# A change to a kernel

A Trainium2 kernel in raw Bass. Each change is traced through the code before it is run; then its result is given, and at the end why.

## The inputs

From the reference program:

~~~python
kernel_name = 'mk_gnn_preln_d4_gnn_r32_d1a783'
~~~

The reference program's inputs, by name, type and shape:

~~~text
x: float32 [3125, 64]
src: int32 [53125]
dst: int32 [53125]
edge_attr_32: float32 [53125, 32]
edge_type_3: int32 [53125]
edge_weight: float32 [53125]
edge_weight1: float32 [53125, 1]
L0_gnn_weight: float32 [3, 64, 64]
L0_gnn_w_ih: float32 [192, 64]
L0_gnn_w_hh: float32 [192, 64]
L0_gnn_b_ih: float32 [192]
L0_gnn_b_hh: float32 [192]
L0_gnn_gamma: float32 [64]
L0_gnn_beta: float32 [64]
L1_gnn_W1p: float32 [128, 64]
L1_gnn_b1p: float32 [128]
L1_gnn_W1n: float32 [128, 64]
L1_gnn_b1n: float32 [128]
L1_gnn_W2p: float32 [64, 128]
L1_gnn_b2p: float32 [64]
L1_gnn_W2n: float32 [64, 128]
L1_gnn_b2n: float32 [64]
L2_gnn_w1: float32 [2, 64, 64]
L2_gnn_root1: float32 [64, 64]
L2_gnn_b1: float32 [64]
L2_gnn_w2: float32 [2, 64, 64]
L2_gnn_root2: float32 [64, 64]
L2_gnn_b2: float32 [64]
L3_gnn_W1: float32 [5, 64, 128]
L3_gnn_b1: float32 [5, 128]
L3_gnn_W2: float32 [5, 128, 64]
L3_gnn_b2: float32 [5, 64]
L3_gnn_We1: float32 [5, 32, 64]
L3_gnn_be1: float32 [5, 64]
L3_gnn_We2: float32 [5, 64, 64]
L3_gnn_be2: float32 [5, 64]
L3_gnn_res_w: float32 [5]
L3_gnn_dot_scale: float32 [5]
L3_gnn_ln_g: float32 [5, 64]
L3_gnn_ln_b: float32 [5, 64]
~~~

## The kernel

This version passes the check below. Parts that the changes do not touch are left out, as marked.

~~~python
import concourse.bass as bass
from concourse import mybir
# ... lines 3 to 8 stand in the diff
N, D, E, ED, L3L, REL = 3125, 64, 53125, 32, 5, 3
TP, TB = 125, 25
GE, EJ = 512, 4
G = -(-E // GE)
UN = 4
GP = G + UN
WIN = 64
# ... lines 16 to 21 stand in the diff
C_B1, C_BE1, C_RES, C_DOT, C_END = 1024, 1025, 1026, 1027, 1028
# ... lines 23 to 25 left out
def gnn_kernel(nc, a, out):
    ctx = ExitStack()
    with ctx:
        def sb(name, shape, dt=F32):
            return ctx.enter_context(nc.sbuf_tensor(name, shape, dt))
# ... lines 31 to 36 stand in the diff
        spline_w = sb("spline_w", [128, GP, EJ, 2])
        rel_w = sb("rel_w", [128, GP, EJ, REL])
# ... lines 39 to 41 left out
        src_i = sb("src_i", [128, GP, EJ], I32)
        srcsign_i = sb("srcsign_i", [128, GP, EJ], I32)
# ... lines 44 to 50 left out
        iota = sb("iota", [128, WIN])
        idx = sb("idx", [128, UN, EJ], I32)
        gath = sb("gath", [128, UN, EJ, D])
        onehot = sb("onehot", [128, 2, EJ, WIN])
        msg_w = sb("msg_w", [128, 2, EJ, REL * D + 3])
        msg = sb("msg", [128, 2, EJ, D])
        attr_in = sb("attr_in", [128, UN, EJ * ED])
        attr_t = sb("attr_t", [128, G + 2, 128])
        hid_e = sb("hid_e", [128, 2, 2 * 128])
        x = sb("x", [TP, TB, D])
# ... lines 61 to 78 stand in the diff
        nbias = sb("nbias", [TP, TB])
        var = sb("var", [TP, TB])
        scratch = wide[:, :, :].rearrange("p b c -> p (b c)")
        rz = scratch[:, 0:32 * D].rearrange("p (q b c) -> p q b c", q=2, c=2 * D)
# ... lines 83 to 93 stand in the diff
        m01 = sb("m01", [2 * D, 3 * D])
# ... lines 95 to 106 left out
        b2pn = sb("b2pn", [TP, 2, D])
# ... lines 108 to 114 stand in the diff
            s = ctx.enter_context(nc.semaphore(name))
            sems.append(s)
            return s
        cleared, loads, loads2 = sem("cleared"), sem("loads"), sem("loads2")
        dve_done, act_done, pe_step, ps_read, pool_done = (
# ... lines 120 to 125 stand in the diff
            sem("swh_sum"), sem("swh_ready"), sem("deg_turned"), sem("deg_read"))
        gates_done, rz_ready, pre_ready, cand_ready, hnew_ready, hnew_turned, ht_ready = (
# ... lines 128 to 130 left out
        gathered = [sem(f"gathered{s}") for s in range(UN)]
        attr_loaded = [sem(f"attr_loaded{s}") for s in range(UN)]
        idx_seen, onehot_built, onehot_ready, summed, acc_added = (
            sem("idx_seen"), sem("onehot_built"), sem("onehot_ready"), sem("summed"), sem("acc_added"))
        attr_turned, attr_kept, attr_seen = sem("attr_turned"), sem("attr_kept"), sem("attr_seen")
        hid_biased = sem("hid_biased")
# ... lines 137 to 142 stand in the diff
        def linked(eng, done):
            count = [0]
            def link(ins):
                count[0] += 1
                ins.then_inc(done, 1)
                eng.wait_ge(done, count[0])
            return link
# ... lines 150 to 158 left out
        with nc.Block() as block:
            @block.gpsimd
            def _(pool):
                nc.gpsimd.memset(raw_i[:], 0).then_inc(cleared, 1)
                nc.gpsimd.memset(raw_f[:], 0.0).then_inc(cleared, 1)
                nc.gpsimd.memset(eg_all[:], 0.0).then_inc(cleared, 1)
# ... lines 165 to 188 stand in the diff
                n = 0
                full, tail = (G - 1) * GE, TAIL
# ... lines 191 to 222 left out
            def _(act):
# ... lines 224 to 251 left out
                for c, name in ((C_B2, "b2"), (C_G, "ln_g"), (C_B, "ln_b")):
                    v = a[f"L3_gnn_{name}"]
                    act.dma_start(eg_all[:, :, c:c + D],
                                  v.unsqueeze(0).to_broadcast([128, L3L, D])).then_inc(loads2, 16)
# ... lines 256 to 262 stand in the diff
                    act.dma_start(eg_all[:, :, c:c + 1],
                                  v.unsqueeze(0).unsqueeze(2).to_broadcast([128, L3L, 1])).then_inc(loads2, 16)
# ... lines 265 to 298 left out
        def layer_norm_relu(v, link, src, dst, done):
# ... lines 300 to 305 stand in the diff
            nc.vector.tensor_copy(win_row[:], first_row[:]).then_inc(windows_set, 1)
        table_h = table[0:N, :].rearrange("(p b) c -> p b c", b=TB)
# ... lines 308 to 310 left out
        def node_cols(ap, b):
            return ap[:, b:b + TB * (TP - 1) + 1:TB]
        with nc.Block() as block:
            @block.vector
            def _(v):
# ... lines 316 to 345 left out
                link(nc.vector.tensor_copy(span[:, 0:1], span_row[:, 0:1]))
# ... lines 347 to 353 stand in the diff
                link(nc.vector.tensor_tensor(w_hh[D:D + 1, 0:2, :], w_hh[D:D + 1, 0:2, :], w_ih[D:D + 1, 1:3, :],
# ... lines 355 to 357 left out
            def _(pool):
                pool.wait_ge(targets_local, 1)
                nc.gpsimd.affine_select(out=raw_f[:, 1, :], in_=raw_f[:, 1, :], compare_op=ALU.is_ge, fill=FAR,
                                        base=E - 1, pattern=[[-1, GE]], channel_multiplier=-GE).then_inc(pool_done, 1)
                pool.wait_ge(pool_done, 1)
# ... lines 363 to 396 left out
            def _(act):
# ... lines 398 to 412 left out
                norm_tiles_act(act, x, h, ACT.Relu, h_ready)
# ... lines 414 to 422 stand in the diff
            nc.vector.tensor_scalar(iota[:], iota[:], float(WIN), None, ALU.add).then_inc(windows_set, 1)
            nc.vector.tensor_scalar(win_f[:], win_f[:], float(WIN), float(N), ALU.add, ALU.min).then_inc(windows_set, 1)
# ... lines 425 to 443 stand in the diff
            return nc.vector.tensor_tensor(
                onehot[:, slot], iota[:].unsqueeze(1).to_broadcast([128, EJ, WIN]),
# ... lines 446 to 459 stand in the diff
                        build_onehot(g, slot).then_inc(onehot_ready, 1)
# ... lines 461 to 466 left out
                                                  ).then_inc(onehot_ready, 1)
# ... lines 468 to 477 stand in the diff
                                                    ps[:, s % 2, 0:WIN], op=ALU.add).then_inc(acc_added, 1)
                            if first_layer:
# ... lines 480 to 485 stand in the diff
                def _(act):
                    if first_layer:
                        act.sem_inc(attr_kept, 2)
# ... lines 489 to 495 stand in the diff
                                    m = nc.scalar.activation(msg_w[:, s % 2, j, r * D:(r + 1) * D], gath[:, s, j, :],
                                                             ACT.Copy, scale=w_c[:, s % 2, j, r:r + 1])
                            m.then_inc(msgw_ready, 1)
                            if first_layer:
                                act.wait_ge(attr_turned, g + 1)
                                act.sem_inc(attr_seen, 1)
                                nc.scalar.copy(attr_t[:, bass.ds(g, 1), :].rearrange("p a c -> p (a c)"),
# ... lines 503 to 511 stand in the diff
                                nc.tensor.transpose(ps[:, 2 + s % 2, 0:128], attr_in[:, s, :],
                                                    ident[:, :]).then_inc(attr_turned, 1)
# ... lines 514 to 518 left out
                            if first_layer:
                                for j in range(EJ):
                                    m = nc.tensor.matmul(ps[0:D + 3, s % 2, WIN:2 * WIN],
# ... lines 522 to 561 stand in the diff
                @block.tensor
                def _(pe):
# ... lines 564 to 573 left out
                        m.then_inc(gates_done, 1)
# ... lines 575 to 599 stand in the diff
                @block.scalar
# ... lines 601 to 607 stand in the diff
                    for q, (b0, b1) in enumerate(CG):
# ... lines 609 to 616 left out
                    keep(len(CG) - 1)
# ... lines 618 to 623 stand in the diff
# ... lines 624 to 631 left out
                        link(nc.vector.tensor_tensor(mx, y[:, b0:b1, :], cn, op=ALU.subtract))
# ... lines 633 to 642 stand in the diff
                    sp.dma_start(table_h, h[:]).then_inc(stored, 16)
                    sp.wait_ge(stored, 16)
                @block.gpsimd
# ... lines 646 to 652 stand in the diff
        def start_sums_pe(pe):
            for c, (b0, b1) in enumerate(C4):
                if c >= 2:
                    pe.wait_ge(ps_read, c - 1)
                for b in range(b0, b1):
# ... lines 658 to 663 stand in the diff
                nc.scalar.copy(by_tile(acc01[:, 0:N])[:, b0:b1, :], tiles4(4 + c % 2, b0, b1, 128)).then_inc(ps_read, 1)
        with nc.Block() as block:
            @block.vector
            def _(v):
# ... lines 668 to 690 left out
                v.wait_ge(h_ready, 2)
# ... lines 692 to 697 stand in the diff
# ... lines 698 to 720 left out
            def _(sp):
                sp.wait_ge(tables_ready, 1)
                sp.dma_start(table_h, wide[:, :, 0:D]).then_inc(stored, 16)
                sp.wait_ge(tables_ready, 2)
                sp.dma_start(table_n, wide[:, :, D:2 * D]).then_inc(stored, 16)
                sp.wait_ge(stored, 32)
# ... lines 727 to 729 left out
        with nc.Block() as block:
# ... lines 731 to 769 left out
            def _(act):
                for c, (b0, b1) in enumerate(C4):
                    act.wait_ge(hnew_turned, c + 1)
                    nc.scalar.copy(hid_t[:, b0 * TP:b1 * TP], ps[:, 2 + c % 2, 0:(b1 - b0) * TP]).then_inc(ht_ready, 1)
                start_sums_act(act)
            @block.vector
            def _(v):
# ... lines 777 to 798 left out
                for c, (b0, b1) in enumerate(C4):
# ... lines 800 to 803 left out
                    nc.vector.tensor_scalar(wide[:, b0:b1, :], wide[:, b0:b1, :], 0.0, None, ALU.max).then_inc(h_ready, 1)
                    if c >= 3:
# ... lines 806 to 811 stand in the diff
                sp.wait_ge(deg_read, len(C4))
                sp.dma_start(table_h, wide[:, :, 0:D]).then_inc(stored, 16)
                sp.dma_start(table_n, wide[:, :, D:2 * D]).then_inc(stored, 16)
                sp.wait_ge(stored, 32)
# ... lines 816 to 829 left out
        with nc.Block() as block:
# ... lines 831 to 843 left out
            def _(v):
# ... lines 845 to 852 left out
                v.wait_ge(swh_ready, len(C4))
                link(nc.vector.tensor_tensor(h[:], wide[:, :, 0:D], wide[:, :, D:2 * D], op=ALU.subtract))
# ... lines 855 to 860 stand in the diff
                norm_tiles_act(act, x, h, ACT.Relu, h_ready)
                for c in range(len(C4)):
                    keep_nodes(act, c)
            @block.gpsimd
            def _(pool):
                pool.wait_ge(swh_sum, len(C4))
                nc.gpsimd.memset(acc01[:], 0.0).then_inc(pool_done, 1)
                pool.wait_ge(pool_done, 1)
            @block.sync
            def _(sp):
                sp.wait_ge(h_ready, 2)
                sp.dma_start(table_h, h[:]).then_inc(stored, 16)
# ... lines 873 to 879 stand in the diff
# ... lines 880 to 896 left out
                def _(v):
                    nc.vector.tensor_copy(spl[:], spl_all[:, bass.ds(l, 1), :].rearrange("p a c -> p (a c)")).then_inc(cleared, 1)
                    for c, (b0, b1) in enumerate(C4):
                        v.wait_ge(swh_sum, c + 1)
                        t = ps[0:TP, c % 2, 0:(b1 - b0) * 128].rearrange("p (b k e) -> p b k e", k=2, e=D)
                        nc.vector.tensor_tensor(wide[:, b0:b1, 0:D], t[:, :, 0, :], row_bc(deg[:, b0:b1, 2], D),
                                                op=ALU.mult).then_inc(part_ready, 1)
# ... lines 904 to 909 stand in the diff
                    for c in range(len(C4)):
                        keep_nodes(act, c)
                @block.gpsimd
                def _(pool):
                    pool.wait_ge(swh_sum, len(C4))
                    nc.gpsimd.memset(acc01[:], 0.0).then_inc(pool_done, 1)
                    pool.wait_ge(pool_done, 1)
                @block.sync
                def _(sp):
                    sp.wait_ge(swh_ready, len(C4))
                    sp.dma_start(table_h, h[:]).then_inc(stored, 16)
                    sp.wait_ge(stored, 16)
# ... lines 922 to 924 left out
            def _(v):
                link = linked(v, dve_done)
                link(nc.vector.tensor_tensor(x[:], x[:], h[:], op=ALU.add))
                layer_norm_relu(v, link, x, y, h_ready)
            @block.scalar
            def _(act):
                norm_tiles_act(act, x, y, ACT.Relu, h_ready)
        rejoin()
        with nc.Fori(0, L3L) as l:
            with nc.Block() as block:
# ... lines 935 to 964 left out
                def _(act):
                    keep_nodes(act, 0)
                    for c, (b0, b1) in enumerate(C4):
                        if c + 1 < len(C4):
                            keep_nodes(act, c + 1)
                        act.wait_ge(swh_sum, c + 1)
                        nc.scalar.activation(hid_t[:, b0 * TP:b1 * TP], ps[:, c % 2, 0:(b1 - b0) * TP], ACT.Identity,
                                             bias=eg[:, C_B1:C_B1 + 1]).then_inc(rz_ready, 1)
                @block.vector
                def _(v):
# ... lines 975 to 987 left out
                    for c in range(len(C4)):
                        leaky(c)
# ... lines 990 to 995 stand in the diff
                    pool.wait_ge(pool_done, 1)
                @block.sync
                def _(sp):
                    sp.dma_start(eg[:], eg_dram[bass.ds(l, 1)].rearrange("a p c -> (a p) c")).then_inc(loads, 16)
                    sp.wait_ge(swh_ready, len(C4))
                    sp.dma_start(table_h, h[:]).then_inc(stored, 16)
                    sp.wait_ge(stored, 16)
            rejoin()
            with nc.Fori(0, SPAN):
# ... lines 1005 to 1011 stand in the diff
                            for s in range(2):
                                act.wait_ge(hid_sum, i * 2 + s + 1)
                                nc.scalar.activation(hid_e[:, s, :], ps[:, 2 + s, 0:256], ACT.Identity,
                                                     bias=eg[:, C_BE1:C_BE1 + 1]).then_inc(hid_biased, 1)
                    @block.tensor
                    def _(pe):
                        def hidden(g, s):
                            for k in range(2):
                                m = nc.tensor.matmul(ps[:, 2 + s, 128 * k:128 * k + 128],
                                                     eg[:, C_WE1 + 128 * k:C_WE1 + 128 * k + 128],
                                                     attr_t[:, bass.ds(g, 1), :].rearrange("p a c -> p (a c)"),
# ... lines 1023 to 1044 stand in the diff
                                                         onehot[:, s % 2, j, :], start=(j == 0), stop=(j == EJ - 1))
                                m.then_inc(summed, 1)
                    @block.vector
                    def _(v):
# ... lines 1049 to 1052 left out
                        for s in range(UN):
                            copy_index(src_i, s, s).then_inc(idx_ready[s], 1)
                        build_onehot(0, 0).then_inc(onehot_ready, 1)
# ... lines 1056 to 1075 stand in the diff
                        next_windows(v)
# ... lines 1077 to 1104 left out
                def _(act):
                    norm_tiles_act(act, y, h, ACT.Identity, h_ready)
# ... lines 1107 to 1109 left out
            def _(v):
                nc.vector.tensor_tensor(x[:], x[:], y[:], op=ALU.add).then_inc(h_ready, 1)
            @block.sync
            def _(sp):
                sp.wait_ge(h_ready, 1)
                sp.dma_start(out.rearrange("(p b) c -> p b c", b=TB), x[:]).then_inc(out_done, 16)
                sp.wait_ge(out_done, 16)
# ... lines 1117 to 1130 left out
~~~

## The check

Each version is built for the chip and then run in the instruction-level simulator with its race detector on. The run must end, and the outputs must be finite and agree with the reference within bounds. A version can fail by a data race, a semaphore race, a deadlock, NaN or inf, wrong values, a read of memory that it has not written, or a refusal by the build. The simulator fills memory that was never written with NaN and refuses most reads of bytes that still belong to an earlier tile.

## Change 1, to the kernel above

~~~diff
--- before.py
+++ after.py
@@ -3,6 +3,8 @@
 from contextlib import ExitStack
 F32 = mybir.dt.float32
 I32 = mybir.dt.int32
+BF16 = mybir.dt.bfloat16
+F16 = mybir.dt.float16
 ALU = mybir.AluOpType
 ACT = mybir.ActivationFunctionType
 AX = mybir.AxisListType.X
@@ -16,6 +18,10 @@
 NC = N + WIN
 TAIL = E - (G - 1) * GE
 SPAN_MAX = -(-N // WIN)
+PAIRS = GP // 2
+MID = N // 2
+NEVER = 5000.0
+PARTS = 3
 FAR = 1.0e6
 LN_EPS = BN_EPS = 1e-5
 C_WE1, C_WE2, C_W1, C_W2, C_B2, C_G, C_B, C_BE2 = 0, 256, 384, 512, 576, 640, 704, 768
@@ -31,6 +37,9 @@
         ctx.enter_context(nc.allow_non_contiguous_dma(reason="columns of biases, loaded once"))
         table = nc.dram_tensor("table", (2 * N, D), F32, kind="Internal").ap()
         eg_dram = nc.dram_tensor("eg_dram", (L3L, 128, C_END), F32, kind="Internal").ap()
+        src_rows = nc.dram_tensor("src_rows", (PAIRS, 2 * 128), F16, kind="Internal").ap()
+        sign_rows = nc.dram_tensor("sign_rows", (PAIRS, 2 * 128), F16, kind="Internal").ap()
+        sign_all = nc.dram_tensor("sign_all", (G, 2, 128), F16, kind="Internal").ap()
         first = sb("first", [G, 2])
         last = sb("last", [G, 1])
         dstrel = sb("dstrel", [128, GP, EJ])
@@ -61,18 +70,18 @@
         h = sb("h", [TP, TB, D])
         y = sb("y", [TP, TB, D])
         wide = sb("wide", [TP, TB, 2 * D])
-        hid_t = sb("hid_t", [128, NC])
+        hid_t = sb("hid_t", [128, TB * 128])
         def laid(t, at):
             return t[:, at:at + GP * EJ].rearrange("p (g j) -> p g j", j=EJ)
         src_f = laid(onehot[:, :, :, :].rearrange("p a j w -> p (a j w)"), 0)
         type_f = laid(gath[:, :, :, :].rearrange("p s j c -> p (s j c)"), 0)
         weight = laid(gath[:, :, :, :].rearrange("p s j c -> p (s j c)"), 512)
-        swh_t = hid_t[0:D + 1, :]
         raw_i = msg_w[0:G].rearrange("p a j c -> p (a j c)")[:, 0:3 * GE].bitcast(I32).rearrange("p (k i) -> p k i", i=GE)
         raw_f = hid_t[0:G, 0:5 * GE].rearrange("p (k i) -> p k i", i=GE)
         h_t = sb("h_t", [D + 1, TB, TP])
         acc01 = sb("acc01", [2 * D, NC])
-        acc2 = sb("acc2", [D + 3, NC])
+        acc2_all = sb("acc2", [128, NC])
+        acc2 = acc2_all[0:D + 3, :]
         deg = sb("deg", [TP, TB, 3])
         ndinv = sb("ndinv", [TP, TB])
         mean = sb("mean", [TP, TB])
@@ -83,11 +92,19 @@
         cand = scratch[:, 32 * D:48 * D].rearrange("p (q b c) -> p q b c", q=2, c=D)
         mix = gath[0:TP].rearrange("p s j c -> p (s j c)").rearrange("p (q b c) -> p q b c", q=2, c=D)
         stats = sb("stats", [TP, TB, 6])
+        parts_n = TB * PARTS * D
+        parts = [sb("parts", [TP, TB, PARTS * D], BF16)[:, :, :],
+                 acc2_all[0:TP, 0:parts_n // 2].bitcast(BF16).rearrange("p (b c) -> p b c", b=TB)]
+        src_hot = [t.bitcast(BF16).rearrange("p (b c) -> p b c", b=TB) for t in (scratch[:, :], hid_t[0:TP, :])]
+        src_bc = sb("src_bc", [128, 2, 2 * 128], F16)
+        node_i = sb("node_i", [TP, TB], I32)
+        node_no = sb("node_no", [TP, TB])
+        rows16 = sb("rows16", [G, 3, 128], F16)
+        sign16 = sb("sign16", [G, 128])
         bn6 = sb("bn6", [D, 7, 6])
         bn2 = sb("bn2", [D, 2])
         bnsc = sb("bnsc", [D, 4])
         ident = sb("ident", [128, 128])
-        ones_row = sb("ones_row", [1, 128])
         epsc = sb("epsc", [128, 1])
         wrel = sb("wrel", [D, REL, D])
         wrel_t = sb("wrel_t", [D, REL * D])
@@ -108,7 +125,7 @@
         spl_all = sb("spl_all", [128, 2, S_END])
         spl = sb("spl", [128, S_END])
         eg_all = attr_t[:, :, :].rearrange("p g c -> p (g c)")[:, 0:L3L * C_END].rearrange("p (l c) -> p l c", c=C_END)
-        eg = sb("eg", [128, C_END])
+        eg = acc2_all[:, 0:C_END]
         ps = ctx.enter_context(nc.psum_tensor("ps", [128, 8, 512], F32))
         sems = []
         def sem(name):
@@ -120,6 +137,7 @@
             sem("dve_done"), sem("act_done"), sem("pe_step"), sem("ps_read"), sem("pool_done"))
         norm_ready, windows_set, msgw_ready = sem("norm_ready"), sem("windows_set"), sem("msgw_ready")
         targets_local, weights_turned, bn_ready = sem("targets_local"), sem("weights_turned"), sem("bn_ready")
+        rows16_ready = sem("rows16_ready")
         tables_ready, part_ready = sem("tables_ready"), sem("part_ready")
         stored, h_ready, var_ready, std_ready = sem("stored"), sem("h_ready"), sem("var_ready"), sem("std_ready")
         swh_sum, swh_ready, deg_turned, deg_read = (
@@ -137,6 +155,9 @@
         hid_sum, hid_ready, gate_done, msg_ready = (
             sem("hid_sum"), sem("hid_ready"), sem("gate_done"), sem("msg_ready"))
         out_done = sem("out_done")
+        src_loaded = [sem(f"src_loaded{q}") for q in range(2)]
+        hot_ready, rows_gathered, rows_summed, gate_biased = (
+            sem("hot_ready"), sem("rows_gathered"), sem("rows_summed"), sem("gate_biased"))
         def rejoin():
             nc.multi_engine_barrier(list(mybir.ALL_ENGINES),
                                     sems_to_clear=range(sems[0].num, sems[-1].num + 1))
@@ -165,24 +186,26 @@
                 nc.gpsimd.memset(spl_all[:], 0.0).then_inc(cleared, 1)
                 nc.gpsimd.memset(ident[:], 0.0).then_inc(pool_done, 1)
                 nc.gpsimd.iota(iota_i[:], pattern=[[1, WIN]], base=0, channel_multiplier=0).then_inc(pool_done, 1)
+                nc.gpsimd.iota(node_i[:], pattern=[[1, TB]], base=-MID, channel_multiplier=TB).then_inc(pool_done, 1)
                 nc.gpsimd.memset(attr_t[:, G:G + 2, :], 0.0).then_inc(pool_done, 1)
                 pool.wait_ge(pool_done, 1)
                 nc.gpsimd.affine_select(out=ident[:], in_=ident[:], compare_op=ALU.not_equal, fill=1.0,
                                         base=0, pattern=[[-1, 128]], channel_multiplier=1).then_inc(pool_done, 1)
                 nc.gpsimd.memset(acc01[:], 0.0).then_inc(pool_done, 1)
                 nc.gpsimd.memset(acc2[:], 0.0).then_inc(pool_done, 1)
-                pool.wait_ge(pool_done, 6)
+                pool.wait_ge(pool_done, 7)
             @block.vector
             def _(v):
                 for t in (dstrel, src_f, type_f, weight, h_t, y, spline_w, first_row, w1pn):
                     nc.vector.memset(t[:], 0.0).then_inc(dve_done, 1)
-                nc.vector.memset(ones_row[:], 1.0).then_inc(dve_done, 1)
                 nc.vector.memset(epsc[:], LN_EPS).then_inc(dve_done, 1)
-                v.wait_ge(dve_done, 11)
+                v.wait_ge(dve_done, 10)
                 nc.vector.memset(h_t[D:D + 1, :, :], 1.0).then_inc(dve_done, 1)
-                v.wait_ge(pool_done, 4)
+                v.wait_ge(pool_done, 5)
                 nc.vector.tensor_copy(iota0[:], iota_i[:]).then_inc(dve_done, 1)
-                v.wait_ge(dve_done, 13)
+                nc.vector.tensor_copy(node_no[:], node_i[:]).then_inc(dve_done, 1)
+                nc.vector.memset(src_bc[:], 0.0).then_inc(dve_done, 1)
+                v.wait_ge(dve_done, 14)
             @block.sync
             def _(sp):
                 sp.wait_ge(cleared, 2)
@@ -256,7 +279,8 @@
                     n += 1
                 for j in range(EJ):
                     o = C_BE2 + j * D
-                    act.dma_start(eg_all[0:1, :, o:o + D], a["L3_gnn_be2"].unsqueeze(0)).then_inc(loads2, 16)
+                    act.dma_start(eg_all[:, :, o:o + D],
+                                  a["L3_gnn_be2"].unsqueeze(0).to_broadcast([128, L3L, D])).then_inc(loads2, 16)
                     n += 1
                 for c, name in ((C_RES, "res_w"), (C_DOT, "dot_scale")):
                     v = a[f"L3_gnn_{name}"]
@@ -300,6 +324,12 @@
             node_stats(v, link, src)
             norm_tiles_dve(v, link, src, dst)
             nc.vector.tensor_scalar(dst[:, 0:HALF, :], dst[:, 0:HALF, :], 0.0, None, ALU.max).then_inc(done, 1)
+        def make_parts(v, link, rows, left, out_parts):
+            for k in range(PARTS):
+                part = out_parts[..., k * D:(k + 1) * D]
+                link(nc.vector.tensor_copy(part, rows if k == 0 else left))
+                if k < PARTS - 1:
+                    link(nc.vector.tensor_tensor(left, rows if k == 0 else left, part, op=ALU.subtract))
         def first_windows(v):
             nc.vector.tensor_copy(iota[:], iota0[:]).then_inc(windows_set, 1)
             nc.vector.tensor_copy(win_f[:], first_row[:]).then_inc(windows_set, 1)
@@ -347,7 +377,15 @@
                 link(nc.vector.tensor_scalar(span[:, 0:1], span[:, 0:1], WIN.bit_length() - 1, None,
                                              ALU.logical_shift_right))
                 link(nc.vector.tensor_scalar(span[:, 0:1], span[:, 0:1], 1.0, None, ALU.add))
+                w3 = raw_f[:, 3, :].rearrange("g (p j) -> g j p", j=EJ)[:, EJ - 1, :]
+                s3 = raw_f[:, 0, :].rearrange("g (p j) -> g j p", j=EJ)[:, EJ - 1, :]
+                link(nc.vector.tensor_scalar(rows16[:, 0, :], s3, float(-MID), None, ALU.add))
+                for k, op in ((1, ALU.is_lt), (2, ALU.is_ge)):
+                    link(nc.vector.tensor_scalar(sign16[:], w3, 0.0, NEVER, op, ALU.mult))
+                    link(nc.vector.tensor_tensor(rows16[:, k, :], sign16[:], rows16[:, 0, :], op=ALU.add))
+                v.sem_inc(rows16_ready, 1)
                 layer_norm_relu(v, link, x, h, h_ready)
+                make_parts(v, link, h[:], wide[:, :, 0:D], parts[0])
                 link(nc.vector.tensor_tensor(b1pn[:, 0], b1pn[:, 0], b1pn[:, 1], op=ALU.subtract))
                 link(nc.vector.tensor_tensor(b2pn[:, 0], b2pn[:, 0], b2pn[:, 1], op=ALU.subtract))
                 v.wait_ge(act_done, 3)
@@ -414,9 +452,23 @@
                 act.wait_ge(act_done, 8)
             @block.sync
             def _(sp):
+                sp.wait_ge(rows16_ready, 1)
+                for pair, k, at in ((src_rows, 0, None), (sign_rows, 1, 0), (sign_rows, 2, 1)):
+                    rows = pair[0:G // 2, :].rearrange("m (e p) -> m e p", e=2)
+                    if at is None:
+                        sp.dma_start(rows.rearrange("m e p -> (m e) p"), rows16[:, k, :]).then_inc(stored, 16)
+                    else:
+                        sp.dma_start(sign_all[:, at, :], rows16[:, k, :]).then_inc(stored, 16)
+                sp.wait_ge(stored, 48)
+                sp.dma_start(sign_rows[0:G // 2, :].rearrange("m (k p) -> m k p", k=2),
+                             sign_all.rearrange("(m e) k p -> m e k p", e=2)[:, 1]).then_inc(loads, 16)
+                sp.dma_start(src_rows[G // 2:PAIRS, :], src_rows[0:PAIRS - G // 2, :]).then_inc(loads, 16)
+                sp.wait_ge(loads, 32)
+                sp.dma_start(sign_rows[G // 2:PAIRS, :], sign_rows[0:PAIRS - G // 2, :]).then_inc(loads, 16)
                 sp.wait_ge(h_ready, 2)
                 sp.dma_start(table_h, h[:]).then_inc(stored, 16)
-                sp.wait_ge(stored, 16)
+                sp.wait_ge(loads, 48)
+                sp.wait_ge(stored, 64)
         rejoin()
         SPAN = nc.values_load(span[0:1, 0:1], min_val=1, max_val=SPAN_MAX)
         def next_windows(v):
@@ -425,19 +477,77 @@
             v.wait_ge(windows_set, 2)
             nc.vector.tensor_copy(win_row[:], win_f[:]).then_inc(windows_set, 1)
             v.wait_ge(windows_set, 3)
-        def gather_rows(pool, rows):
+        def on_pe(s, both):
+            return both or s % 2 == 1
+        def gather_rows(pool, rows, both):
             with pool.Fori(0, G // UN) as i:
                 for s in range(UN):
                     pool.wait_ge(idx_ready[s], i + 1)
                     pool.sem_inc(idx_seen, 1)
-                    for j in range(EJ):
+                    for j in range(EJ - on_pe(s, both)):
                         nc.gpsimd.indirect_dma_start(
                             out=gath[:, s, j, :], out_offset=None, in_=table[0:rows, :],
                             in_offset=bass.IndirectOffsetOnAxis(ap=idx[:, s, j:j + 1], axis=0),
                         ).then_inc(gathered[s], 16)
             for s in range(UN):
-                pool.wait_ge(gathered[s], 16 * EJ * (G // UN))
+                pool.wait_ge(gathered[s], 16 * (EJ - on_pe(s, both)) * (G // UN))
             pool.dma_reset(range(gathered[0].num, gathered[-1].num + 1))
+        def rows_here(eng, i, s, both):
+            per_turn = 16 * (EJ - on_pe(s, both))
+            eng.wait_ge(gathered[s], i * per_turn + per_turn)
+            if both:
+                eng.wait_ge(rows_summed, i * UN + s + 1)
+            elif on_pe(s, both):
+                eng.wait_ge(rows_summed, i * 2 + s // 2 + 1)
+        def load_sources(sp, pairs, m, q):
+            row = pairs[bass.ds(m, 1), :].to_broadcast([128, 2 * 128])
+            sp.dma_start(src_bc[:, q, :], row).then_inc(src_loaded[q], 16)
+        def hot_half(q, half, both, signed):
+            c0 = 0 if both or signed else 128
+            for b in range(*((0, 13) if half == 0 else (13, TB))):
+                t = nc.vector.tensor_scalar(src_hot[q][:, b, c0:256], src_bc[0:TP, q, c0:256],
+                                            node_no[:, b:b + 1], None, ALU.is_equal)
+            return t
+        def gather_pe(q, odd, signed, bank):
+            terms = [(k, b) for k in range(1 + signed) for b in range(TB)]
+            for n, (k, b) in enumerate(terms):
+                c0 = k * 128 if signed else odd * 128
+                m = nc.tensor.matmul(ps[:, bank, 0:PARTS * D], src_hot[q][:, b, c0:c0 + 128], parts[k][:, b, :],
+                                     start=(n == 0), stop=(n == len(terms) - 1))
+            m.then_inc(rows_gathered, 1)
+        def sum_parts(slot, bank):
+            return nc.vector.tensor_reduce(gath[:, slot, EJ - 1, :],
+                                           ps[:, bank, 0:PARTS * D].rearrange("p (k c) -> p c k", k=PARTS),
+                                           AX, ALU.add)
+        def step_hot_dve(v, i, s, both, signed):
+            if s % 2 == 0:
+                v.wait_ge(src_loaded[s // 2], i * 16 + 32)
+                hot_half(s // 2, 0, both, signed)
+            else:
+                hot_half(s // 2, 1, both, signed).then_inc(hot_ready, 1)
+        def step_gather_pe(pe, i, s, both, signed):
+            if on_pe(s, both):
+                pe.wait_ge(hot_ready, i * 2 + s // 2 + 2)
+                pe.wait_ge(rows_summed, i * UN + s + 1 if both else i * 2 + s // 2 + 1)
+                gather_pe((s // 2 + 1) % 2, s % 2, signed, 6 + s % 2)
+        def step_sum_dve(v, i, s, both):
+            if on_pe(s, both):
+                v.wait_ge(rows_gathered, i * UN + s + 3 if both else i * 2 + s // 2 + 2)
+                sum_parts((s + 2) % UN, 6 + s % 2).then_inc(rows_summed, 1)
+        def first_hot_dve(v, both, signed):
+            for q in range(2):
+                v.wait_ge(src_loaded[q], 16)
+                hot_half(q, 0, both, signed)
+                hot_half(q, 1, both, signed).then_inc(hot_ready, 1)
+            for g in range(2):
+                if on_pe(g, both):
+                    v.wait_ge(rows_gathered, g + 1 if both else 1)
+                    sum_parts(g, 6 + g).then_inc(rows_summed, 1)
+        def first_gather_pe(pe, both, signed):
+            pe.wait_ge(hot_ready, 1)
+            for g in range(2):
+                if on_pe(g, both):
+                    gather_pe(0, g, signed, 6 + g)
         def group(ap, g):
             return ap[:, bass.ds(g, 1), :].rearrange("p a j -> p (a j)")
         def build_onehot(g, slot):
@@ -446,14 +556,15 @@
                 group(dstrel, g).unsqueeze(2).to_broadcast([128, EJ, WIN]), op=ALU.is_equal)
         def copy_index(index, g, slot):
             return nc.vector.tensor_scalar(idx[:, slot, :], group(index, g), 0.0, None, ALU.add)
-        def weighted_pass(index, weights, R, first_layer):
-            rows = 2 * N if index is srcsign_i else N
+        def weighted_pass(index, weights, R, first_layer, both):
+            signed = index is srcsign_i
+            rows, pairs = (2 * N, sign_rows) if signed else (N, src_rows)
             built = 3 if first_layer else 2
             adds = 2 if first_layer else 1
             with nc.Block(no_gpsimd_drain=True) as block:
                 @block.gpsimd
                 def _(pool):
-                    gather_rows(pool, rows)
+                    gather_rows(pool, rows, both)
                 @block.vector
                 def _(v):
                     def prepare(g, slot):
@@ -468,10 +579,12 @@
                     for s in range(UN):
                         copy_index(index, s, s).then_inc(idx_ready[s], 1)
                     prepare(0, 0)
+                    first_hot_dve(v, both, signed)
                     with v.Fori(0, G // UN) as i:
                         for s in range(UN):
                             g = i * UN + s
                             prepare(g + 1, (s + 1) % 2)
+                            step_hot_dve(v, i, s, both, signed)
                             col = v.value_load(win_row[0:1, bass.ds(g, 1)], min_val=0, max_val=N)
                             v.wait_ge(summed, g + 1)
                             nc.vector.tensor_tensor(acc01[:, bass.ds(col, WIN)], acc01[:, bass.ds(col, WIN)],
@@ -480,6 +593,7 @@
                                 nc.vector.tensor_tensor(acc2[:, bass.ds(col, WIN)], acc2[:, bass.ds(col, WIN)],
                                                         ps[0:D + 3, s % 2, WIN:2 * WIN], op=ALU.add).then_inc(acc_added, 1)
                             copy_index(index, g + UN, s).then_inc(idx_ready[s], 1)
+                            step_sum_dve(v, i, s, both)
                             v.wait_ge(acc_added, adds * g + adds)
                     next_windows(v)
                 @block.scalar
@@ -489,7 +603,7 @@
                     with act.Fori(0, G // UN) as i:
                         for s in range(UN):
                             g = i * UN + s
-                            act.wait_ge(gathered[s], i * (16 * EJ) + 16 * EJ)
+                            rows_here(act, i, s, both)
                             act.wait_ge(onehot_ready, built * g + built)
                             for j in range(EJ):
                                 for r in range(R):
@@ -503,9 +617,11 @@
                                                ps[:, 2 + s % 2, 0:128]).then_inc(attr_kept, 1)
                 @block.tensor
                 def _(pe):
+                    first_gather_pe(pe, both, signed)
                     with pe.Fori(0, G // UN) as i:
                         for s in range(UN):
                             g = i * UN + s
+                            step_gather_pe(pe, i, s, both, signed)
                             if first_layer:
                                 pe.wait_ge(attr_loaded[s], i * 16 + 16)
                                 pe.wait_ge(attr_kept, g + 1)
@@ -522,40 +638,62 @@
                                                          msg_w[:, s % 2, j, 2 * D:3 * D + 3],
                                                          onehot[:, s % 2, j, :], start=(j == 0), stop=(j == EJ - 1))
                             m.then_inc(summed, 1)
-                if first_layer:
-                    @block.sync
-                    def _(sp):
-                        attr = a["edge_attr_32"]
-                        def load(g, s, parts=128):
-                            rows = attr[bass.ds(g * GE, parts * EJ), :]
-                            sp.dma_start(attr_in[0:parts, s, :],
-                                         rows.rearrange("(p j) k -> p (j k)", j=EJ)).then_inc(attr_loaded[s], 16)
+                @block.sync
+                def _(sp):
+                    for q in range(2):
+                        load_sources(sp, pairs, q, q)
+                    if not first_layer:
+                        source_loop(sp, pairs)
+                        return
+                    attr = a["edge_attr_32"]
+                    def load(g, s, parts=128):
+                        rows = attr[bass.ds(g * GE, parts * EJ), :]
+                        sp.dma_start(attr_in[0:parts, s, :],
+                                     rows.rearrange("(p j) k -> p (j k)", j=EJ)).then_inc(attr_loaded[s], 16)
+                    for s in range(UN):
+                        load(s, s)
+                    with sp.Fori(0, G // UN - 2) as i:
                         for s in range(UN):
-                            load(s, s)
-                        with sp.Fori(0, G // UN - 2) as i:
-                            for s in range(UN):
-                                sp.wait_ge(attr_turned, i * UN + s + 1)
-                                load(i * UN + s + UN, s)
-                        for s in range(UN - 1):
-                            sp.wait_ge(attr_turned, G - 2 * UN + s + 1)
-                            load(G - UN + s, s)
-                        sp.wait_ge(attr_turned, G - UN)
-                        whole, rest = TAIL // EJ, TAIL % EJ
-                        if rest:
-                            e0 = E - rest
-                            sp.dma_start(attr_in[whole:whole + 1, UN - 1, 0:rest * ED],
-                                         attr[e0:E, :].rearrange("j k -> (j k)").unsqueeze(0)).then_inc(loads, 16)
-                            sp.wait_ge(loads, 16)
-                        load(G - 1, UN - 1, parts=whole)
+                            sp.wait_ge(attr_turned, i * UN + s + 1)
+                            load(i * UN + s + UN, s)
+                            if s % 2:
+                                next_sources(sp, pairs, i, s // 2)
+                    for s in range(UN - 1):
+                        sp.wait_ge(attr_turned, G - 2 * UN + s + 1)
+                        load(G - UN + s, s)
+                        if s % 2:
+                            next_sources(sp, pairs, G // UN - 2, s // 2)
+                    sp.wait_ge(attr_turned, G - UN)
+                    whole, rest = TAIL // EJ, TAIL % EJ
+                    if rest:
+                        e0 = E - rest
+                        sp.dma_start(attr_in[whole:whole + 1, UN - 1, 0:rest * ED],
+                                     attr[e0:E, :].rearrange("j k -> (j k)").unsqueeze(0)).then_inc(loads, 16)
+                        sp.wait_ge(loads, 16)
+                    load(G - 1, UN - 1, parts=whole)
+                    next_sources(sp, pairs, G // UN - 2, 1)
+                    for q in range(2):
+                        next_sources(sp, pairs, G // UN - 1, q)
+                    for q in range(2):
+                        sp.wait_ge(src_loaded[q], 16 * (G // UN + 1))
             rejoin()
-        def weighted_round(index, weights, R, first_layer=False):
+        def next_sources(sp, pairs, i, q):
+            sp.wait_ge(hot_ready, i * 2 + q + 1)
+            load_sources(sp, pairs, i * 2 + q + 2, q)
+        def source_loop(sp, pairs):
+            with sp.Fori(0, G // UN) as i:
+                for q in range(2):
+                    next_sources(sp, pairs, i, q)
+            for q in range(2):
+                sp.wait_ge(src_loaded[q], 16 * (G // UN + 1))
+        def weighted_round(index, weights, R, first_layer=False, both=False):
             with nc.Fori(0, SPAN):
-                weighted_pass(index, weights, R, first_layer)
+                weighted_pass(index, weights, R, first_layer, both)
         C4 = chunks(TB, 4)
         C8 = chunks(TB, 8)
         def tiles4(bank, b0, b1, parts=D):
             return ps[0:parts, bank, 0:(b1 - b0) * TP].rearrange("p (b n) -> p b n", n=TP)
-        CG = [(0, 7), (7, 13), (13, 19), (19, TB)]
+        CG = [(0, 8), (8, 15), (15, 21), (21, TB)]
         with nc.Fori(0, 2):
             weighted_round(src_i, rel_w, REL, first_layer=True)
             with nc.Block() as block:
@@ -575,25 +713,25 @@
                     def turn(q):
                         pe.wait_ge(hnew_ready, q + 1)
                         b0, b1 = CG[q]
-                        for c in range(2):
+                        for c in range(-(-(b1 - b0) // 4)):
                             for b in range(b0 + 4 * c, min(b1, b0 + 4 * c + 4)):
                                 o = (b - b0 - 4 * c) * TP
                                 m = nc.tensor.transpose(ps[0:D, 4 * (q % 2) + c, o:o + TP], h[:, b, :],
                                                         ident[0:TP, 0:TP])
                             m.then_inc(hnew_turned, 1)
+                    for b in range(TB):
+                        m = nc.tensor.transpose(ps[0:TP, 7, 3 * b:3 * b + 3], node_cols(acc2[D:D + 3], b),
+                                                ident[D:D + 3, D:D + 3])
+                    m.then_inc(deg_turned, 1)
                     for q in range(len(CG)):
+                        if q == 1:
+                            pe.wait_ge(deg_read, 1)
                         if q >= 2:
                             pe.wait_ge(ht_ready, 2 * q - 2)
                         gates(q)
                         if q >= 1:
                             turn(q - 1)
                     turn(len(CG) - 1)
-                    for b in range(TB):
-                        if b == 0:
-                            pe.wait_ge(ht_ready, 2 * len(CG))
-                        m = nc.tensor.transpose(ps[0:TP, 0, 3 * b:3 * b + 3], node_cols(acc2[D:D + 3], b),
-                                                ident[D:D + 3, D:D + 3])
-                    m.then_inc(deg_turned, 1)
                 def gate_bank(q):
                     n = CG[q][1] - CG[q][0]
                     return ps[0:TP, 4 * (q % 2):4 * (q % 2) + 4, :].rearrange("p k (t c) -> p (k t) c", t=2)[:, 0:n, :]
@@ -601,7 +739,7 @@
                 def _(act):
                     def keep(q):
                         b0, b1 = CG[q]
-                        for c in range(2):
+                        for c in range(-(-(b1 - b0) // 4)):
                             act.wait_ge(hnew_turned, 2 * q + c + 1)
                             t0, t1 = b0 + 4 * c, min(b1, b0 + 4 * c + 4)
                             nc.scalar.copy(h_t[0:D, t0:t1, :], tiles4(4 * (q % 2) + c, t0, t1)).then_inc(ht_ready, 1)
@@ -618,6 +756,8 @@
                 @block.vector
                 def _(v):
                     link = linked(v, dve_done)
+                    v.wait_ge(deg_turned, 1)
+                    nc.vector.tensor_copy(deg[:], ps[0:TP, 7, 0:3 * TB].rearrange("p (b k) -> p b k", k=3)).then_inc(deg_read, 1)
                     for q, (b0, b1) in enumerate(CG):
                         n = b1 - b0
                         t = gate_bank(q)
@@ -633,10 +773,9 @@
                         link(nc.vector.tensor_tensor(mx, mx, z_, op=ALU.mult))
                         nc.vector.tensor_tensor(h[:, b0:b1, :], cn, mx, op=ALU.add).then_inc(hnew_ready, 1)
                     v.wait_ge(hnew_ready, len(CG))
+                    make_parts(v, link, h[:], wide[:, :, 0:D], parts[0])
                     link(nc.vector.tensor_copy(y[:], h[:]))
                     first_windows(v)
-                    v.wait_ge(deg_turned, 1)
-                    link(nc.vector.tensor_copy(deg[:], ps[0:TP, 0, 0:3 * TB].rearrange("p (b k) -> p b k", k=3)))
                 @block.sync
                 def _(sp):
                     sp.wait_ge(hnew_ready, len(CG))
@@ -646,7 +785,6 @@
                 def _(pool):
                     pool.wait_ge(gates_done, len(CG))
                     nc.gpsimd.memset(acc01[:], 0.0).then_inc(pool_done, 1)
-                    pool.wait_ge(deg_turned, 1)
                     nc.gpsimd.memset(acc2[:], 0.0).then_inc(pool_done, 1)
                     pool.wait_ge(pool_done, 2)
             rejoin()
@@ -658,6 +796,10 @@
                     t = nc.tensor.transpose(ps[:, 4 + c % 2, (b - b0) * TP:(b - b0 + 1) * TP], wide[:, b, :],
                                             ident[0:TP, 0:TP])
                 t.then_inc(pe_step, 1)
+        def signed_parts(v, link):
+            for k in range(2):
+                make_parts(v, link, wide[:, :, k * D:(k + 1) * D],
+                           hid_t[0:TP, :].rearrange("p (b k c) -> p b k c", b=TB, k=2)[:, :, k, :], parts[k])
         def start_sums_act(act):
             for c, (b0, b1) in enumerate(C4):
                 act.wait_ge(pe_step, c + 1)
@@ -692,6 +834,8 @@
                 for k in range(2):
                     nc.vector.tensor_tensor(wide[:, :, k * D:(k + 1) * D], h[:], row_bc(deg[:, :, k], D),
                                             op=ALU.mult).then_inc(tables_ready, 1)
+                v.wait_ge(tables_ready, 2)
+                signed_parts(v, link)
                 first_windows(v)
             @block.scalar
             def _(act):
@@ -806,6 +950,8 @@
                         next_tables(c - 3)
                 for c in range(len(C4) - 3, len(C4)):
                     next_tables(c)
+                v.wait_ge(deg_read, len(C4))
+                signed_parts(v, linked(v, dve_done))
                 first_windows(v)
             @block.sync
             def _(sp):
@@ -855,6 +1001,8 @@
                 link(nc.vector.tensor_tensor(h[:], h[:], const_bc(b2pn[:, 0]), op=ALU.add))
                 link(nc.vector.scalar_tensor_tensor(flat(x[:]), flat(h[:]), 0.0, flat(x[:]), ALU.max, ALU.add))
                 layer_norm_relu(v, link, x, h, h_ready)
+                v.wait_ge(h_ready, 2)
+                make_parts(v, link, h[:], wide[:, :, 0:D], parts[0])
                 first_windows(v)
             @block.scalar
             def _(act):
@@ -873,7 +1021,7 @@
                 sp.wait_ge(stored, 16)
         rejoin()
         with nc.Fori(0, 2) as l:
-            weighted_round(src_i, spline_w, 2)
+            weighted_round(src_i, spline_w, 2, both=True)
             with nc.Block() as block:
                 @block.tensor
                 def _(pe):
@@ -904,6 +1052,8 @@
                         v.wait_ge(part_ready, c + 1)
                         nc.vector.tensor_tensor(h[:, b0:b1, :], wide[:, b0:b1, 0:D], t[:, :, 1, :],
                                                 op=ALU.add).then_inc(swh_ready, 1)
+                    v.wait_ge(swh_ready, len(C4))
+                    make_parts(v, linked(v, dve_done), h[:], wide[:, :, 0:D], parts[0])
                     first_windows(v)
                 @block.scalar
                 def _(act):
@@ -990,6 +1140,8 @@
                         if c >= 1:
                             table_rows(c - 1)
                     table_rows(len(C4) - 1)
+                    v.wait_ge(swh_ready, len(C4))
+                    make_parts(v, linked(v, dve_done), h[:], wide[:, :, 0:D], parts[0])
                 @block.gpsimd
                 def _(pool):
                     nc.gpsimd.memset(acc01[0:D, :], 0.0).then_inc(pool_done, 1)
@@ -1005,7 +1157,12 @@
                 with nc.Block(no_gpsimd_drain=True) as block:
                     @block.gpsimd
                     def _(pool):
-                        gather_rows(pool, N)
+                        gather_rows(pool, N, False)
+                    @block.sync
+                    def _(sp):
+                        for q in range(2):
+                            load_sources(sp, src_rows, q, q)
+                        source_loop(sp, src_rows)
                     @block.scalar
                     def _(act):
                         with act.Fori(0, (G + 2) // 2) as i:
@@ -1023,22 +1180,22 @@
                                                      start=True, stop=True)
                             m.then_inc(hid_sum, 1)
                         def gates(s):
-                            nc.tensor.matmul(ps[:, 4 + s, 0:256], ones_row[:], eg[0:1, C_BE2:C_BE2 + 256],
-                                             start=True, stop=False)
                             for k in range(2):
                                 m = nc.tensor.matmul(ps[:, 4 + s, 128 * k:128 * k + 128], hid_e[:, s, 128 * k:128 * k + 128],
-                                                     eg[:, C_WE2:C_WE2 + 128], start=False, stop=(k == 1))
+                                                     eg[:, C_WE2:C_WE2 + 128], start=True, stop=True)
                             m.then_inc(gate_done, 1)
                         hidden(0, 0)
                         hidden(1, 1)
                         pe.wait_ge(hid_ready, 1)
                         gates(0)
+                        first_gather_pe(pe, False, False)
                         with pe.Fori(0, G // UN) as i:
                             for s in range(UN):
                                 g = i * UN + s
                                 pe.wait_ge(hid_ready, g + 2)
                                 gates((s + 1) % 2)
                                 hidden(g + 2, s % 2)
+                                step_gather_pe(pe, i, s, False, False)
                                 pe.wait_ge(msg_ready, g + 1)
                                 for j in range(EJ):
                                     m = nc.tensor.matmul(ps[0:D, s % 2, 0:WIN], msg[:, s % 2, j, :],
@@ -1056,20 +1213,26 @@
                         v.wait_ge(onehot_ready, 1)
                         leak(0, 0)
                         leak(1, 1)
+                        first_hot_dve(v, False, False)
                         with v.Fori(0, G // UN) as i:
                             for s in range(UN):
                                 g = i * UN + s
-                                v.wait_ge(gathered[s], i * (16 * EJ) + 16 * EJ)
+                                m = msg[:, s % 2].rearrange("p j c -> p (j c)")
                                 v.wait_ge(gate_done, g + 1)
-                                nc.vector.tensor_tensor(msg[:, s % 2].rearrange("p j c -> p (j c)"),
-                                                        gath[:, s].rearrange("p j c -> p (j c)"),
-                                                        ps[:, 4 + s % 2, 0:256], op=ALU.mult).then_inc(msg_ready, 1)
+                                nc.vector.tensor_tensor(m, eg[:, C_BE2:C_BE2 + 256], ps[:, 4 + s % 2, 0:256],
+                                                        op=ALU.add).then_inc(gate_biased, 1)
+                                v.wait_ge(gate_biased, g + 1)
+                                rows_here(v, i, s, False)
+                                nc.vector.tensor_tensor(m, gath[:, s].rearrange("p j c -> p (j c)"), m,
+                                                        op=ALU.mult).then_inc(msg_ready, 1)
                                 build_onehot(g + 1, (s + 1) % 2).then_inc(onehot_ready, 1)
+                                step_hot_dve(v, i, s, False, False)
                                 col = v.value_load(win_row[0:1, bass.ds(g, 1)], min_val=0, max_val=N)
                                 v.wait_ge(summed, g + 1)
                                 nc.vector.tensor_tensor(acc01[0:D, bass.ds(col, WIN)], acc01[0:D, bass.ds(col, WIN)],
                                                         ps[0:D, s % 2, 0:WIN], op=ALU.add).then_inc(acc_added, 1)
                                 copy_index(src_i, g + UN, s).then_inc(idx_ready[s], 1)
+                                step_sum_dve(v, i, s, False)
                                 leak(g + 2, s % 2)
                                 v.wait_ge(onehot_ready, g + 2)
                                 v.wait_ge(acc_added, g + 1)
~~~

### Trace

1. The hunks, in order.
- Dtypes: BF16 and F16. Constants: PAIRS = 54, MID = 1562, NEVER = 5000, PARTS = 3 (E = 53125 gives G = 104, GP = 108, TAIL = 389).
- DRAM: `src_rows`, `sign_rows`, `sign_all`.
- SBUF: `hid_t` grows to 3200 columns; `swh_t` goes; `acc2` becomes a view of `acc2_all`, which also holds `eg` and `parts[1]`; `src_hot` lies over `wide` and `hid_t`; new `parts`, `src_bc`, `node_i`, `node_no`, `rows16`, `sign16`; `ones_row` goes.
- Semaphores: `rows16_ready`, `src_loaded`, `hot_ready`, `rows_gathered`, `rows_summed`, `gate_biased`.
- Init block: one more iota, with shifted `pool_done` and `dve_done` counts. be2 is broadcast to 128 partitions.
- `make_parts` is defined. The second block forms `rows16`, calls `make_parts` on `h`, and sync stores the rows.
- Helpers for gathering by matmul in banks 6 and 7; `weighted_pass` uses them; sync loads sources.
- GRU block: CG regrouped, degrees moved to bank 7 and read first.
- `signed_parts` and `make_parts` added at block ends.
- Edge block: be2 added by Vector, sources gathered partly by PE.

2. Shapes of the aliases. `parts_n` = 25·3·64 = 4800, so 2400 fp32 columns of `acc2_all` (3189 wide) bitcast to 4800 bf16. `scratch` has 25·128 = 3200 fp32, or 6400 bf16 = 25·256, and `hid_t` matches. `eg` takes 1028 of 3189 columns. All fit.

3. Does `parts[1]` or `eg` overwrite a live `acc2`? `acc2` is accumulated only with `first_layer=True`, inside `nc.Fori(0, 2)`. `signed_parts` comes after that loop, and `eg` is loaded later in the L3 loop, which calls `make_parts` only on `parts[0]`. The lifetimes are disjoint.

4. Init counts. Pool now issues memset, iota, iota, memset, affine_select, memset, memset on `pool_done`: 7, matching `pool.wait_ge(pool_done, 7)`. Vector issues 9 + 1 = 10, then 1, 2 and 1 more: 14. The wait at 10 precedes the `h_t` row write. These agree.

5. Numbers in fp16. `rows16[:, 0]` spans -1562..1562, exact below 2048. Masked rows are 3438..6562; rounding cannot bring them into the range of `node_no`. The row chosen, `j p` at EJ-1, matches edge g·512 + 4p + 3. Padding holds source 0, a valid node.

6. Sync stores of rows. Three DMAs add 48 to `stored`, and `sp.wait_ge(stored, 48)` precedes every read of them. Two DMAs then bring `loads` to 32, waited for before `sign_rows` is re-read. The last waits are 48 and 64. Each wait is a full total. Whether another engine counts on `loads` in that block is in left-out lines.

7. Second block, Vector stream:
`layer_norm_relu(v, link, x, h, h_ready)`
`make_parts(v, link, h[:], wide[:, :, 0:D], parts[0])`.
Who writes all of `h`? The printed end of `layer_norm_relu` is `nc.vector.tensor_scalar(dst[:, 0:HALF, :], ...).then_inc(done, 1)`, which finishes only columns below HALF and waits for nothing afterwards. The scalar engine in the same block runs `norm_tiles_act(act, x, h, ACT.Relu, h_ready)`. Its share must be the other tiles: the sync engine needs `sp.wait_ge(h_ready, 2)` before it stores `h`, one increment from each engine.

8. Is there a wait between? The first operation in `make_parts` is `tensor_copy(part, rows)` with rows = all of `h[:]`. `link` issues an operation, increments `dve_done` and waits for it; it never waits on `h_ready`. The next printed cross-engine wait is `v.wait_ge(act_done, 3)`, after both `b1pn` and `b2pn` operations, too late. So Vector's read of `h[:, HALF:, :]` and ScalarE's write of it are unordered. The Trainium skill's architecture page says engines run in parallel and synchronize only through semaphores, so program text orders nothing here.

9. Could the hidden body of `norm_tiles_dve` wait for ACT's finished tiles? Its lines are left out. The same call in the later block is followed by an added `v.wait_ge(h_ready, 2)` before its `make_parts`, which would be needless if the helper already ordered both. Within Vector too, the relu on `dst[:, 0:HALF]` has its increment on `h_ready`, not on `dve_done`, so the copy's read of that half also has no completion wait. The Trainium skill's VectorE page warns that the drain does not make a same-engine read-after-write safe. Finding: an unordered access to `h`.

10. Remaining places. GRU: deg transposes go to bank 7, and q = 1 uses banks 4..7; `pe.wait_ge(deg_read, 1)` stands before gates(1). CG of 8 tiles fills four banks at two each, and turns take two chunks of four; the last group of 4 gives one. Group 0's turns use banks 4 and 5 as before in the loop order. Here `make_parts` follows `v.wait_ge(hnew_ready, len(CG))`, so it is ordered.

11. Gather pipeline, not both. First: hot pairs 0 and 1 built, `hot_ready` = 2; PE gathers group 1 to bank 7, `rows_gathered` = 1; Vector sums slot 1, `rows_summed` = 1. i = 0, s = 1: Vector builds pair 2 (`hot_ready` 3); PE needs `hot_ready` 2 and `rows_summed` 1, gathers pair 1, and Vector waits for `rows_gathered` 2, writing slot 3. s = 2 rewrites `src_hot[1]`, after that wait. s = 3: PE needs `hot_ready` 3, gathers pair 2. i = 25, s = 3 needs 53 of 54 and `rows_gathered` 53. Slot reuse is behind `summed` of the same step. It closes.

12. Does the attr loop deadlock against `src_loaded`? At s = 0 Vector waits for `src_loaded[0]` 32, loaded after `attr_turned` 2. PE reaches the second transpose needing `attr_kept` 2 (seeded), `rows_summed` 1, and group 0's messages; the one-hot of group 0 is ready. It proceeds. At s = 2, `attr_turned` 4 needs `hot_ready` 3 and `rows_summed` 2, both from s = 1. It proceeds.

13. Edge block: removing the bias matmul makes both half-bank matmuls `start=True, stop=True` in disjoint columns, and neither accumulates later, so cleared bits lose nothing. `eg[:, C_BE2:...]` now exists on all 128 partitions. `gate_biased` is waited for at g + 1 before the multiply.

14. Weighing. Indices, aliases and the new pipeline hold. The one fault is `make_parts` in the second block reading `h` while ScalarE may still write its half, with no wait on `h_ready`. No printed schedule orders it, and it is met before any weighted round. The forecast is a data race on `h`; the reserve is for a hidden wait inside the normalising helpers.

Verdict before the run: it fails with a data race (chance of passing: 8 in 100).

### Result

The version failed with a data race.

~~~text
RaceCondition: Single-core race (core 0)
READ(h) without proper synchronization with prior op WRITE(h) which is Activation instruction #38, but this READ is only synchronized with Activation instructions through #37.
Prior Instruction I-384 : ACT Activation wait:S[norm_ready]>=1 out=[dt.float32@h_set+832:[[1600, 125], [1, 64]]] in=[dt.float32@x_set+832:[[1600, 125], [1, 64]], dt.float32@nbias_set+13:[[25, 125], [1, 1]], dt.float32@var_set+13:[[25, 125], [1, 1]], 0] func=ActivationFunctionType.Relu 
Current Instruction I-296 : DVE TensorCopy out=[dt.bfloat16@parts_set:[[4800, 125], [192, 25], [1, 64]]] in=[dt.float32@h_set:[[1600, 125], [1, 1600]]]  update:S[dve_done]++1
~~~

## Trying a fix

Step 8 found it. The READ, I-296, is `make_parts`' first TensorCopy of all 25 tiles of `h`; the WRITE, ACT #38 (I-384), is the tile at offset 832 = 13·64. The repair must make Vector wait for both `h_ready` increments before that copy.

~~~diff
--- before.py
+++ after.py
@@ -386,4 +386,5 @@
                 v.sem_inc(rows16_ready, 1)
                 layer_norm_relu(v, link, x, h, h_ready)
+                v.wait_ge(h_ready, 2)
                 make_parts(v, link, h[:], wide[:, :, 0:D], parts[0])
                 link(nc.vector.tensor_tensor(b1pn[:, 0], b1pn[:, 0], b1pn[:, 1], op=ALU.subtract))
~~~

The wait covers ScalarE's tiles and Vector's own relu, and matches the count that sync uses before storing `h`. It adds no increment. A deadlock would need ScalarE to await a later Vector step before its tiles, which is unlikely although its preceding lines are left out. The other printed `make_parts` calls have waits. The larger risk is a second fault in the matmul gathering or in the reuse of `wide`, hidden by this early stop. Chance of passing: 69 in 100.

The patched version passed the check.

The run confirms that both waited increments close the race on `h`, and no other fault showed; it was not run on a chip. The patch cures the fault. It gives up only the overlap of Vector's later work in that block with ScalarE's remaining tiles. No other printed `make_parts` call needs mending. The forecast's "unlikely" on a deadlock guessed at left-out lines of ScalarE; the pass settles it.

## Why change 1 failed

The deciding rule is stated by the Trainium skill's architecture page: engines run in parallel and synchronize only through semaphores. `link` counts Vector's own instructions on `dve_done` and says nothing of ScalarE's.

In its printed lines the older code had no Vector read of ScalarE's tiles of `h` there: the relu reads only `dst[:, 0:HALF, :]`, and the store of all of `h` stands after `sp.wait_ge(h_ready, 2)`.

A chip could therefore form `parts[0]` from unfinished rows of `h` (not run).

The trace in hindsight. The forecast of the trace was right. Steps 7 and 8 decided it.

Step 10 is false where it says "Group 0's turns use banks 4 and 5". The index `4 * (q % 2) + c` gives banks 0 and 1 for q = 0; banks 4 and 5 belong to odd q.

Step 13 is false where it says "half-bank matmuls". Each writes 128 of 512 columns, a quarter of a bank.

Steps 7 and 9 inferred ScalarE's tiles and the missing wait from left-out helpers; the message settles both. Step 9's second concern, Vector's own relu read without a completion wait, is covered in the patched version by the count of 2 on `h_ready`. That version's pass also agrees, in the simulator, with what steps 11 and 12 found on the gather pipeline.

To carry over. When a change adds a full read of a buffer whose tiles two engines share out, check that the read is ordered, by a wait or by a chain of waits, after the writes of both engines. A semaphore that only the reader's own instructions raise does not order the other engine's writes.
